# A change to a kernel

A Trainium2 kernel in raw Bass. Each change is traced through the code before it is run; then its result is given, and at the end why.

## The inputs

The reference program's inputs, by name, type and shape:

~~~text
L0_attn_x: float32 [4, 1024, 256]
L0_attn_W0: float32 [256, 256]
L0_attn_A_init: float32 [256, 8]
L0_attn_B_init: float32 [8, 256]
L0_attn_log_lr: float32 [256]
L0_attn_Wq: float32 [256, 256]
L0_attn_Wk: float32 [256, 256]
L0_attn_Wv: float32 [256, 256]
L0_attn_Wo: float32 [256, 256]
L0_attn_Wg: float32 [256, 256]
L0_attn_ln_g: float32 [256]
L0_attn_ln_b: float32 [256]
L0_attn_ls_g: float32 [256]
L0_ffn_gate_w: float32 [16, 256]
L0_ffn_Wg: float32 [16, 512, 256]
L0_ffn_Wu: float32 [16, 512, 256]
L0_ffn_Wd: float32 [16, 256, 512]
L0_ffn_Ws_g: float32 [512, 256]
L0_ffn_Ws_u: float32 [512, 256]
L0_ffn_Ws_d: float32 [256, 512]
L1_attn_gamma: float32 [256]
L1_attn_beta: float32 [256]
L1_attn_Wq: float32 [256, 1024]
L1_attn_Wkv: float32 [256, 2048]
L1_attn_Wo: float32 [1024, 256]
L1_ffn_Wr: float32 [8, 256]
L1_ffn_br: float32 [8]
L1_ffn_Wl1: float32 [8, 256, 1024]
L1_ffn_bl1: float32 [8, 1024]
L1_ffn_Wl2: float32 [8, 512, 256]
L1_ffn_bl2: float32 [8, 256]
L1_ffn_biases_N: float32 [8]
~~~

## The kernel

This version passes the check below. Parts that the changes do not touch are left out, as marked.

~~~python
from contextlib import ExitStack
import numpy as np
import concourse.bass as bass
from concourse import mybir
F32 = mybir.dt.float32
F32R = mybir.dt.float32r
I32 = mybir.dt.int32
U32 = mybir.dt.uint32
ALU = mybir.AluOpType
ACT = mybir.ActivationFunctionType
AX = mybir.AxisListType.X
ds = bass.ds
P = 128
B, T, C = 4, 1024, 256
N = B * T
NT = N // P
KC = C // P
CH = 512
NCH = N // CH
TC = CH // P
# ... lines 21 to 23 left out
CAP = 2 * T // E0
KF = F0 // P
HEADS, DH = 16, 64
INNER = HEADS * DH
PAIRS = HEADS // 2
TB = T // P
QKV = 3 * 2 * DH
SCALE = DH ** -0.5
# ... lines 32 to 35 left out
class Steps:
# ... lines 37 to 47 left out
    def wait(self):
        at = self.base + self.k
        self.eng.wait_ge(self.sem, at if self.turn is None else self.turn * self.per_turn + at)
class Scope:
# ... lines 52 to 54 left out
    def sb(self, name, cols, dt=F32, rows=P):
        return self.ctx.enter_context(self.nc.sbuf_tensor(f"{self.name}_{name}", [rows, cols], dt))
# ... lines 57 to 60 left out
    def sem(self, name):
        self.held.append(self.nc.alloc_semaphore(f"{self.name}_{name}"))
# ... lines 63 to 73 left out
class Norm:
    def __init__(self, s, name):
        self.stats = s.sb(name + "_stats", NT * 6)
        self.mean, self.var, self.rstd, self.t, self.u, self.std = (s.sb(f"{name}_{x}", NT) for x in ("mean", "var", "rstd", "t", "u", "std"))
# ... lines 78 to 106 left out
def normalize(nc, name, d, first):
    with ExitStack() as ctx:
# ... lines 109 to 112 left out
        ident = s.sb("ident", P)
        gate_w = s.sb("gate_w", KC * n_exp)
        gain, off = s.sb("gain", KC), s.sb("off", KC)
        nx, nh = Norm(s, "nx"), Norm(s, "nh")
# ... lines 117 to 137 left out
        with nc.Block() as block:
            @block.sync
            def _(sp):
                sp.dma_start(ident[:, :], d.ident).then_inc(consts, 16)
# ... lines 142 to 158 left out
                if not first:
                    with sp.Fori(0, H) as i:
                        for u in range(2):
                            sp.wait_ge(turned_sb[u], KC * H + KC * (i + 1))
                            for c in range(KC):
                                sp.dma_start(d.hT1[c * P:(c + 1) * P, ds(i * T + u * CH, CH)],
# ... lines 165 to 174 left out
            def _(dve):
                st = Steps(dve, dve_steps)
                if first:
                    for g in range(NCH):
                        dve.wait_ge(x_in[g], 16)
                        for t in range(g * TC, (g + 1) * TC):
                            st.done(dve.bn_stats(nx.stats[:, t * 6:t * 6 + 6], x[:, t * C:(t + 1) * C]))
                else:
                    for g in range(NCH):
                        dve.wait_ge(x_in[g], 16)
                    with dve.Fori(0, H) as i:
                        st.loop(i, 2 * (2 + TC))
                        for u in range(2):
# ... lines 188 to 195 left out
                            for t in range(TC):
                                ins = dve.bn_stats(nx.stats[:, ds(i * (2 * TC * 6) + (u * TC + t) * 6, 6)],
# ... lines 198 to 201 left out
                nx.spread(dve, st)
                nx.invert(dve, st)
                with dve.Fori(0, H) as i:
                    st.loop(i, 2 * 2 * TC)
                    for u in range(2):
                        dve.wait_ge(turned_ps[u], KC * i)
                        dve.wait_ge(stored[u], 16 * i)
                        for t in range(TC):
                            at = i * (2 * TC) + (u * TC + t)
                            ins = dve.tensor_scalar(stage[u][:, t * C:(t + 1) * C], x[:, ds(at * C, C)],
                                                    nx.mean[:, ds(at, 1)], nx.rstd[:, ds(at, 1)], ALU.subtract, ALU.mult)
# ... lines 213 to 215 left out
                        for t in range(TC):
                            at = i * (2 * TC) + (u * TC + t)
                            st.done(dve.bn_stats(nh.stats[:, ds(at * 6, 6)], stage[u][:, t * C:(t + 1) * C]))
# ... lines 219 to 221 left out
                st.done(dve.reciprocal(nx.t[:, :], nx.rstd[:, :]))
                st.wait()
                st.done(dve.tensor_tensor(out=nx.t[:, :], in0=nx.t[:, :], in1=nh.mean[:, :], op=ALU.mult))
                st.done(dve.tensor_tensor(out=nh.rstd[:, :], in0=nx.rstd[:, :], in1=nh.rstd[:, :], op=ALU.mult))
                st.wait()
                st.done(dve.tensor_tensor(out=nh.mean[:, :], in0=nx.t[:, :], in1=nx.mean[:, :], op=ALU.add))
                st.wait()
                with dve.Fori(0, H) as i:
                    st.loop(i, 2 * TC)
                    for u in range(2):
                        dve.wait_ge(turned_ps[u], KC * H + KC * i)
                        dve.wait_ge(stored[u], 16 * H)
                        for t in range(TC):
                            at = i * (2 * TC) + (u * TC + t)
                            st.done(dve.tensor_scalar(stage[u][:, t * C:(t + 1) * C], x[:, ds(at * C, C)],
                                                      nh.mean[:, ds(at, 1)], nh.rstd[:, ds(at, 1)], ALU.subtract, ALU.mult))
# ... lines 238 to 241 left out
            def _(pe):
                pe.wait_ge(consts, 64)
                def turn(i, u, sweep):
                    pe.wait_ge(stage_ready[u], i + 1 + sweep * H)
                    for c in range(KC):
                        pe.wait_ge(turned_sb[u], KC * (i + sweep * H))
                        for t in range(TC):
                            last = pe.transpose(ps[2 * u + c][:, t * P:(t + 1) * P],
                                                stage[u][:, t * C + c * P:t * C + (c + 1) * P], ident[:, :])
# ... lines 251 to 265 left out
            def _(act):
# ... lines 267 to 272 left out
                nx.root(act)
                with act.Fori(0, H) as i:
                    for u in range(2):
                        act.wait_ge(log_ps[u], i)
                        for c in range(KC):
                            act.wait_ge(turned_ps[u], KC * i + c + 1)
                            act.activation(turned[u][:, c * CH:(c + 1) * CH], ps[2 * u + c], ACT.Copy).then_inc(turned_sb[u], 1)
                            if first:
                                act.activation(xT[:, ds(i * (2 * CH) + c * N + u * CH, CH)], ps[2 * u + c], ACT.Copy)
                        act.wait_ge(log_ps[u], i + 1)
                        act.activation(logT[:, ds(i * (2 * CH) + u * CH, CH)], ps[4 + u][0:n_exp, :], ACT.Copy).then_inc(log_sb[u], 1)
                nh.root(act)
                act.wait_ge(consts, 64)
                with act.Fori(0, H) as i:
                    for u in range(2):
                        if not first:
                            act.wait_ge(stored[u], 16 * H + 16 * KC * i)
                        for c in range(KC):
                            act.wait_ge(turned_ps[u], KC * H + KC * i + c + 1)
                            dst = d.hT[:, ds(i * (2 * CH) + c * N + u * CH, CH)] if first else turned[u][:, c * CH:(c + 1) * CH]
                            act.activation(dst, ps[2 * u + c], ACT.Identity, scale=gain[:, c:c + 1], bias=off[:, c:c + 1]).then_inc(turned_sb[u], 1)
def bcast(ap, n):
    return ap.unsqueeze(2).to_broadcast([ap.shape[0], ap.shape[1], n])
def first_layer(nc, d):
    with ExitStack() as ctx:
# ... lines 298 to 303 left out
        pos = s.sb("pos", T)
        ones = s.sb("ones", CH)
        sg, su, sd = s.sb("sg", KC * F0), s.sb("su", KC * F0), s.sb("sd", KF * C)
        ident = s.sb("ident", P)
# ... lines 308 to 310 left out
        work = s.sb("work", T, rows=B * E0)
# ... lines 312 to 334 left out
        with nc.Block() as block:
            @block.sync
            def _(sp):
                sp.dma_start(logT[:, :], d.logT["n0"]).then_inc(router_in, 16)
                sp.dma_start(ident[:, :], d.ident).then_inc(router_in, 16)
                for dst, src in ((a_t, d.w["A"]), (b_t, d.w["B"]), (w0, d.w["W0"]), (wo, d.w["Wo"]), (ls, d.w["ls"]),
                                 (lr_at, d.w["lr"]), (wk, d.w["Wk"]), (wv, d.w["Wv"]), (sg, d.w["Ws_g"]), (su, d.w["Ws_u"]),
                                 (sd, d.w["Ws_d"]), (wq, d.w["Wq"]), (wg, d.w["Wg"]), (pos, d.pos), (row0, d.row0)):
                    sp.dma_start(dst[:, :], src).then_inc(consts, 16)
# ... lines 344 to 356 left out
            def _(pe):
                pe.wait_ge(router_in, 32)
                for t in range(NT):
                    b, j = t // TB, t % TB
                    at = (j * B + b) * E0
                    last = pe.transpose(ps[4][:, at:at + E0], logT[:, t * P:(t + 1) * P], ident[0:E0, 0:E0])
# ... lines 363 to 368 left out
                for j in range(TB):
                    bank = 6 + j // 4
                    last = pe.transpose(ps[bank][0:B * E0, (j % 4) * P:(j % 4 + 1) * P], probs[:, j * B * E0:(j + 1) * B * E0], ident[:, :])
# ... lines 372 to 374 left out
                def project(bank, w, c, rhs, signal):
                    for k in range(KC):
                        last = pe.matmul(bank, w[:, k * C + c * P:k * C + (c + 1) * P], rhs(k), start=k == 0, stop=k == KC - 1)
                    last.then_inc(signal, 1)
                with pe.Fori(0, HB) as i:
                    for u in range(2):
                        g = i * 2 + u
                        def h(k):
                            return d.hT[:, ds(i * T + k * N + u * CH, CH)]
                        def xn(k):
                            return d.xnT[:, ds(i * T + k * N + u * CH, CH)]
                        def up(f):
                            pair = ps[4 + 2 * (f % 2):6 + 2 * (f % 2)]
                            for w, bank in zip((sg, su), pair):
                                for k in range(KC):
                                    last = pe.matmul(bank, w[:, k * F0 + f * P:k * F0 + (f + 1) * P], xn(k), start=k == 0, stop=k == KC - 1)
# ... lines 391 to 431 left out
                pe.transpose(ps[4][:, 0:B * E0], picks_at[:, :], ident[0:B * E0, 0:B * E0])
                pe.transpose(ps[4][:, B * E0:2 * B * E0], picks_w[:, :], ident[0:B * E0, 0:B * E0]).then_inc(picks_ps, 1)
            @block.scalar
            def _(act):
# ... lines 436 to 440 left out
                for j in range(2):
                    act.activation(work[:, j * CH:(j + 1) * CH], ps[6 + j][0:B * E0, :], ACT.Copy).then_inc(rows_sb, 1)
                with act.Fori(0, HB) as i:
                    for u in range(2):
# ... lines 445 to 448 left out
                        for c in range(KC):
                            act.wait_ge(k_ps, 2 * g + c + 1)
                            act.activation(k_sb[c][:, :], ps[c], ACT.Copy).then_inc(k_done, 1)
                        gelu(0)
                        gelu(1)
                        for c in range(KC):
                            act.wait_ge(y_ps, 2 * g + c + 1)
                            act.activation(y_sb[c][:, :], ps[c], ACT.Copy).then_inc(y_done, 1)
# ... lines 457 to 462 left out
                        for j in range(2):
                            act.wait_ge(dn_ps, 2 * g + j + 1)
                            act.activation(z_st[u][:, j * 2 * C:(j + 1) * 2 * C], ps[4 + j], ACT.Copy).then_inc(dn_done, 1)
# ... lines 466 to 468 left out
            def _(dve):
# ... lines 470 to 494 left out
                with dve.Fori(0, HB) as i:
                    st.loop(i, 2 * (2 * 3 + 4 * KC) + KC)
                    for u in range(2):
# ... lines 498 to 501 left out
                        def pick(r):
                            st.done(dve.max(best[:, :], work[:, :]))
                            st.wait()
                            at = i * 32 + (u * 2 + r) * 8
                            dve.tensor_copy(picks_w[:, ds(at, 8)], best[:, :])
# ... lines 507 to 509 left out
                            st.done(dve.tensor_copy(picks_at[:, ds(at, 8)], best_at[:, :]))
# ... lines 511 to 563 left out
def experts(nc, d):
    with ExitStack() as ctx:
        s = Scope(nc, "ex", ctx)
        wg, wu, wd = ([s.sb(f"{n}{u}", w) for u in range(2)] for n, w in (("wg", KC * F0), ("wu", KC * F0), ("wd", KF * C)))
        ident = s.sb("ident", P)
# ... lines 569 to 579 left out
        with nc.Block() as block:
            @block.sync
            def _(sp):
                sp.dma_start(ident[:, :], d.ident).then_inc(consts, 16)
# ... lines 584 to 595 left out
            def _(pool):
                by_expert = d.slot_row[:, :].rearrange("p (b e) -> p b e", b=B)
                def gather(i, u):
                    pool.wait_ge(scattered[u], 16 * B * i)
                    pool.tensor_copy(rows[u][:, :].unsqueeze(2), by_expert[:, :, ds(i * 2 + u, 1)]).then_inc(picked, 1)
# ... lines 601 to 626 left out
            def _(pe):
                def turn(i, u):
# ... lines 629 to 631 left out
                    for c in range(KC):
                        for b in range(B):
                            last = pe.transpose(ps[c][:, b * P:(b + 1) * P], xg[u][:, b * C + c * P:b * C + (c + 1) * P], ident[:, :])
                        last.then_inc(t_ps, 1)
                def expert(i, u, follow):
# ... lines 637 to 639 left out
                    for f in range(KF):
                        pe.wait_ge(hid_done, KF * e + max(f - 1, 0))
                        for w, bank in ((wg[u], ps[2 + 2 * (f % 2)]), (wu[u], ps[3 + 2 * (f % 2)])):
                            for k in range(KC):
                                last = pe.matmul(bank, w[:, k * F0 + f * P:k * F0 + (f + 1) * P], xT[u][k][:, :], start=k == 0, stop=k == KC - 1)
# ... lines 645 to 657 left out
                    expert(i, 0, lambda: turn(i, 1))
                    expert(i, 1, lambda: turn(i + 1, 0))
                expert(HE - 1, 0, lambda: turn(HE - 1, 1))
                expert(HE - 1, 1, lambda: None)
            @block.scalar
            def _(act):
                def turned(e, u):
                    for c in range(KC):
                        act.wait_ge(t_ps, KC * e + c + 1)
                        act.activation(xT[u][c][:, :], ps[c], ACT.Copy).then_inc(xt_done, 1)
                def gelus(e):
                    for f in range(KF):
                        act.wait_ge(ffn_ps, KF * e + f + 1)
                        act.activation(gel[f % 2][:, :], ps[2 + 2 * (f % 2)], ACT.Gelu).then_inc(gel_done, 1)
                turned(0, 0)
                with act.Fori(0, HE - 1) as i:
                    for u in range(2):
                        gelus(i * 2 + u)
                        turned(i * 2 + u + 1, 1 - u)
                gelus(E0 - 2)
                turned(E0 - 1, 1)
                gelus(E0 - 1)
            @block.vector
            def _(dve):
                with dve.Fori(0, HE) as i:
                    for u in range(2):
                        e = i * 2 + u
                        for f in range(KF):
                            dve.wait_ge(gel_done, KF * e + f + 1)
                            dve.tensor_tensor(out=hid[f][:, :], in0=gel[f % 2][:, :], in1=ps[3 + 2 * (f % 2)], op=ALU.mult).then_inc(hid_done, 1)
                        dve.wait_ge(scattered[u], 16 * B * i)
                        for b in range(B):
                            if b % 2 == 0:
                                dve.wait_ge(dn_ps, 2 * e + b // 2 + 1)
                            dve.tensor_scalar(eo[u][:, b * C:(b + 1) * C], ps[6 + b // 2][:, (b % 2) * C:(b % 2 + 1) * C],
                                              d.slot_w[:, ds(b * E0 + e, 1)], None, ALU.mult).then_inc(eo_done, 1)
UNITS = 2 * TB
LAG = 4
QW = 2 * P
BF16 = mybir.dt.bfloat16
def pair_plan(now, follow):
    plan, x = [], 0
    def add(*event):
        plan.append(event)
    def turned_operands(count):
        nonlocal x
        for _ in range(count if follow else 0):
            add("X", x)
# ... lines 706 to 723 stand in the diff
        for n in range(TB):
            add("A", n)
        turned_operands(12)
        for n in range(LAG):
            add("N", n)
# ... lines 729 to 737 stand in the diff
        s = Scope(nc, "at", ctx)
        h = s.sb("h", KC * T)
        w = [s.sb(f"w{u}", KC * QKV) for u in range(2)]
        wo = s.sb("wo", PAIRS * C)
        cos, sin = s.sb("cos", TB * 2 * DH), s.sb("sin", TB * 4 * DH)
        ident = s.sb("ident", P)
        ident_b, mask_b = s.sb("ident_b", P, BF16), s.sb("mask_b", P, BF16)
        mask = s.sb("mask", P)
        t1, t2, rot = ([s.sb(f"{n}{j}", 4 * DH) for j in range(2)] for n in ("t1", "t2", "rot"))
        parts = s.sb("parts", TB * 12 * DH)
        qT = [[s.sb(f"qT{u}{e}", T, F32R) for e in range(2)] for u in range(2)]
        kT = [[[s.sb(f"kT{u}{e}{o}", T, F32R) for o in range(2)] for e in range(2)] for u in range(2)]
        v = [s.sb(f"v{u}", TB * 2 * DH) for u in range(2)]
        p = [s.sb(f"p{j}", T) for j in range(LAG)]
        pT = [[s.sb(f"pT{j}{e}", (j + 1) * 2 * QW) for e in range(2)] for j in range(4)]
        nmax, rsum = s.sb("nmax", UNITS), s.sb("rsum", UNITS)
        oT = s.sb("oT", T)
        y, y_stage = s.sb("y", TB * C), s.sb("y_stage", TB * C)
        ps = s.banks()
        ring = [ps[4], ps[5]]
        def scores(n):
            at = n % 2 * 2 * CH
            return s.all_banks[:, at:at + (n // 2 + 1) * P]
        consts, bf_done = s.sem("consts"), s.sem("bf_done")
        h_in, y_out = s.sem("h_in"), s.sem("y_out")
        w_in = s.sems("w_in")
        qkv_ps, qkv_read, rot_done, hi_done, lo_done = (s.sem(x) for x in ("qkv_ps", "qkv_read", "rot_done", "hi_done", "lo_done"))
        s_ps, max_done, exp_done, inv_done, norm_done = (s.sem(x) for x in ("s_ps", "max_done", "exp_done", "inv_done", "norm_done"))
        full, read = s.sems("full"), s.sems("read")
        o_ps, o_done = s.sem("o_ps"), s.sem("o_done")
        y_staged, y_zero = s.sem("y_staged"), s.sem("y_zero")
        zeros_made, slots_zeroed = s.sem("zeros_made"), s.sem("slots_zeroed")
        ZERO_PARTS = SLOTS * C // (P * TB * C)
        FIRST_PLAN, BOTH, LAST = pair_plan(False, True), pair_plan(True, True), pair_plan(True, False)
        R_FIRST, R_PAIR = FIRST_PLAN[1] // 2, BOTH[1] // 2
        assert LAST[1] == BOTH[1] - 12 and not BOTH[1] % 2 and not FIRST_PLAN[1] % 2
        def run(eng, act_on, end=lambda b: None):
            act_on(FIRST_PLAN[0], -1, -1, 1)
            with eng.Fori(0, B - 1) as b:
                with eng.Fori(0, PAIRS // 2) as i:
                    for u in range(2):
                        act_on(BOTH[0], b * PAIRS + (i * 2 + u), i * 2 + u, u)
                end(b)
            it = (B - 1) * PAIRS
            with eng.Fori(0, PAIRS // 2 - 1) as i:
                for u in range(2):
                    act_on(BOTH[0], i * 2 + (it + u), i * 2 + u, u)
            act_on(BOTH[0], it + PAIRS - 2, PAIRS - 2, 0)
            act_on(LAST[0], it + PAIRS - 1, PAIRS - 1, 1)
            end(B - 1)
        def ring_uses(plan, it):
            return 0 if plan is FIRST_PLAN[0] else it * R_PAIR + R_FIRST
        def part(t, m, o):
            return parts[:, ((t * 4 + m) * 3 + o) * DH:((t * 4 + m) * 3 + o + 2) * DH]
        def tile_parts(t):
            return parts[:, t * 12 * DH:(t + 1) * 12 * DH].rearrange("p (m o c) -> p m o c", m=4, o=3)
        with nc.Block() as block:
            @block.sync
            def _(sp):
                for dst, src in ((ident, d.ident), (mask, d.mask), (wo, d.w["wo1"]), (cos, d.cos), (sin, d.sin)):
                    sp.dma_start(dst[:, :], src).then_inc(consts, 16)
                def open_sequence(b):
                    for c in range(KC):
                        sp.dma_start(h[:, c * T:(c + 1) * T], d.hT1[c * P:(c + 1) * P, ds(b * T, T)]).then_inc(h_in, 16)
                    sp.wait_ge(h_in, (b + 1) * (16 * KC))
                    for u in range(2):
                        sp.dma_start(w[u][:, :], d.w["qkv"][u * P:(u + 1) * P, :]).then_inc(w_in[u], 16)
                def other_weights(b):
                    with sp.Fori(0, PAIRS // 2 - 1) as i:
                        for u in range(2):
                            sp.wait_ge(qkv_ps, (b * PAIRS + (i * 2 + u + 1)) * TB)
                            sp.dma_start(w[u][:, :], d.w["qkv"][ds(i * (2 * P) + (2 + u) * P, P), :]).then_inc(w_in[u], 16)
                def store(b):
                    sp.wait_ge(y_staged, b + 1)
                    sp.dma_start(d.y[ds(b * T, T), :].rearrange("(t p) c -> p t c", p=P), tiles(y_stage[:, :], TB)).then_inc(y_out, 16)
                open_sequence(0)
                sp.wait_ge(zeros_made, 1)
                for j in range(ZERO_PARTS):
                    sp.dma_start(d.xd[j * TB * P:(j + 1) * TB * P, :].rearrange("(p r) c -> p (r c)", p=P), y_stage[:, :]).then_inc(slots_zeroed, 16)
                with sp.Fori(0, B - 1) as b:
                    other_weights(b)
                    sp.wait_ge(qkv_ps, (b + 1) * (PAIRS * TB))
                    open_sequence(b + 1)
                    store(b)
                other_weights(B - 1)
                store(B - 1)
                sp.wait_ge(slots_zeroed, 16 * ZERO_PARTS)
                sp.wait_ge(y_out, 16 * B)
            @block.tensor
            def _(pe):
                pe.wait_ge(consts, 16 * 5)
# ... lines 829 to 836 stand in the diff
                            pe.wait_ge(qkv_read, nx * TB + n)
                            for k in range(KC):
                                last = pe.matmul(ps[7][:, 0:QKV], h[:, k * T + n * P:k * T + (n + 1) * P],
                                                 w[1 - u][:, k * QKV:(k + 1) * QKV], start=k == 0, stop=k == KC - 1)
                            last.then_inc(qkv_ps, 1)
# ... lines 842 to 849 stand in the diff
                            last.then_inc(full[bank], 1)
                        elif kind in "SN":
                            e, t = n % 2, n // 2
                            of, x = (it, u) if kind == "S" else (nx, 1 - u)
                            if kind == "N" and n == 0:
                                for bank in range(2):
                                    pe.wait_ge(read[bank], r + (last_x + 1 - bank) // 2)
                            if plan is not FIRST_PLAN[0] or n >= 2:
                                pe.wait_ge(exp_done, of * UNITS + (n - 1))
                            width = (t + 1) * P
                            for at in range(0, width, CH):
                                to = min(at + CH, width)
                                bank = ps[2 * e + at // CH]
                                pe.matmul(bank[:, 0:to - at], qT[x][e][:, t * P:(t + 1) * P], kT[x][e][0][:, at:to], start=True, stop=False)
                                if to == width:
                                    pe.matmul(bank[:, to - at - P:to - at], ident_b[:, :], mask_b[:, :], start=False, stop=False,
# ... lines 866 to 882 stand in the diff
                            for k in range(2 * (n + 1)):
                                skip = max(0, k * P - n * QW)
                                for e in range(2):
                                    last = pe.matmul(ps[6][e * DH:(e + 1) * DH, skip:QW], v[u][:, (k * 2 + e) * DH:(k * 2 + e + 1) * DH],
# ... lines 887 to 895 stand in the diff
                                                 start=True, stop=True)
                            last.then_inc(full[bank], 1)
                run(pe, act_on)
            @block.scalar
            def _(act):
                act.wait_ge(consts, 16 * 5)
                act.activation(ident_b[:, :], ident[:, :], ACT.Copy).then_inc(bf_done, 1)
# ... lines 903 to 940 stand in the diff
                def act_on(plan, it, pr, u):
                    nx = it + 1
                    def rotate(n):
                        pool.wait_ge(lo_done, nx * TB + max(n - 1, 0))
                        pool.wait_ge(qkv_read, nx * TB + n + 1)
                        pool.tensor_tensor(out=rot[n % 2][:, :], in0=t1[n % 2][:, :], in1=t2[n % 2][:, :], op=ALU.add).then_inc(rot_done, 1)
                    def low(n):
                        pool.wait_ge(hi_done, nx * TB + n + 1)
                        x4 = rot[n % 2][:, :].rearrange("p (m c) -> p m c", m=4)
                        p4 = tile_parts(n)
                        pool.tensor_tensor(out=p4[:, :, 1, :], in0=x4, in1=p4[:, :, 0, :], op=ALU.subtract).then_inc(lo_done, 1)
                    if plan is not LAST[0]:
                        for n in range(TB + 1):
                            if n < TB:
                                rotate(n)
                            if n >= 1:
                                low(n - 1)
                run(pool, act_on)
            @block.vector
            def _(dve):
                dve.wait_ge(consts, 16 * 5)
                dve.memset(y_stage[:, :], 0.0).then_inc(zeros_made, 1)
                dve.memset(y[:, :], 0.0).then_inc(y_zero, 1)
                def end(b):
                    for x in range(2):
                        dve.wait_ge(read[x], (b + 1) * (PAIRS * R_PAIR) + R_FIRST - (6 if isinstance(b, int) else 0))
                    dve.wait_ge(slots_zeroed, 16 * ZERO_PARTS)
                    dve.wait_ge(y_out, b * 16)
                    dve.tensor_copy(y_stage[:, :], y[:, :]).then_inc(y_staged, 1)
                    dve.wait_ge(y_staged, b + 1)
                    dve.memset(y[:, :], 0.0).then_inc(y_zero, 1)
                    dve.wait_ge(y_zero, b + 2)
                def act_on(plan, it, pr, u):
                    r, nx = ring_uses(plan, it), it + 1
                    alone = plan is FIRST_PLAN[0]
                    def invert(of, n):
                        dve.wait_ge(exp_done, of * UNITS + n + 1)
                        dve.reciprocal(rsum[:, n:n + 1], rsum[:, n:n + 1]).then_inc(inv_done, 1)
# ... lines 979 to 989 stand in the diff
                            dve.tensor_reduce(out=nmax[:, n:n + 1], in_=scores(n), axis=AX, op=ALU.max, negate=True).then_inc(max_done, 1)
                            if n >= 2:
                                invert(of, n - 2)
                            elif not alone:
                                invert(it, UNITS - 2 + n)
# ... lines 995 to 1002 stand in the diff
                            dve.tensor_tensor(out=t1[n % 2][:, :].rearrange("p (m e c) -> p m e c", m=2, e=2),
                                              in0=ps[7][:, 0:4 * DH].rearrange("p (m e c) -> p m e c", m=2, e=2),
                                              in1=cos[:, n * 2 * DH:(n + 1) * 2 * DH].rearrange("p (m c) -> p m c", m=2).unsqueeze(2).to_broadcast([P, 2, 2, DH]),
                                              op=ALU.mult)
                            dve.tensor_tensor(out=t2[n % 2][:, :].rearrange("p (m h c) -> p m h c", m=4, h=2),
# ... lines 1008 to 1023 stand in the diff
                run(dve, act_on, end)
def route(nc, d):
    with ExitStack() as ctx:
        s = Scope(nc, "rt", ctx)
        W = NT * E1
        ident, before, ones = s.sb("ident", P), s.sb("before", P), s.sb("ones", P)
        logT = s.sb("logT", N, rows=E1)
        br, bias, rank = s.sb("br", E1), s.sb("bias", E1), s.sb("rank", E1)
        tile_no = s.sb("tile_no", SLOT_TILES)
        xn = s.sb("xn", NT * C)
        sc, bi, w, tmp, slot = (s.sb(n, W) for n in ("sc", "bi", "w", "tmp", "slot"))
        m = [s.sb(f"m{k}", W) for k in range(TOP)]
        both, tot, run_ = s.sb("both", W), s.sb("tot", W), s.sb("run", W)
        line = s.sb("line", W)
        top, sums = s.sb("top", NT), s.sb("sums", NT)
        wk = [s.sb(f"wk{k}", NT) for k in range(TOP)]
        cnt, cnt_i, til, end, off = s.sb("cnt", E1), s.sb("cnt_i", E1, I32), s.sb("til", E1), s.sb("end", E1), s.sb("off", E1)
        eid = [s.sb(f"eid{j}", SLOT_TILES) for j in range(2)]
        slot_f = s.sb("slot_f", TOP * NT)
        ps = s.banks()
        consts, log_in, xn_in = s.sem("consts"), s.sem("log_in"), s.sem("xn_in")
        tok_ps, less_max, expd, masks, counted, steps, slots_done, sent = (s.sem(x) for x in (
            "tok_ps", "less_max", "expd", "masks", "counted", "steps", "slots_done", "sent"))
        def te(ap):
            return ap[:, :].rearrange("p (t e) -> p t e", e=E1)
        def et(ap):
            return ap[:, :].rearrange("p (e t) -> p e t", t=NT)
        def over_t(ap):
            return ap[:, :].unsqueeze(1).to_broadcast([P, NT, E1])
        with nc.Block() as block:
            @block.sync
            def _(sp):
                sp.dma_start(logT[:, :], d.logT["n1"]).then_inc(log_in, 16)
                for dst, src in ((ident, d.ident), (before, d.before), (br, d.w["br"]), (bias, d.w["bias"]), (rank, d.rank), (tile_no, d.tile_no)):
                    sp.dma_start(dst[:, :], src).then_inc(consts, 16)
                sp.dma_start(tiles(xn[:, :], NT), d.xn["n1"].rearrange("(t p) c -> p t c", p=P)).then_inc(xn_in, 16)
                for dst, src in ((d.moe_ident, d.ident), (d.moe_w1, d.w["w1"]), (d.moe_w2, d.w["w2"]), (d.moe_b1, d.w["bl1"]), (d.moe_b2, d.w["bl2"])):
                    sp.dma_start(dst[:, :], src).then_inc(d.moe_in, 16)
            @block.gpsimd
            def _(pool):
                pool.wait_ge(xn_in, 16)
                pool.wait_ge(slots_done, 1)
                for k in range(TOP):
                    for t in range(NT):
                        pool.indirect_dma_start(out=d.xd, out_offset=bass.IndirectOffsetOnAxis(ap=d.tok_slot[:, k * NT + t:k * NT + t + 1], axis=0),
                                                in_=xn[:, t * C:(t + 1) * C], in_offset=None).then_inc(sent, 16)
                pool.wait_ge(sent, 16 * TOP * NT)
            @block.tensor
            def _(pe):
                pe.wait_ge(log_in, 16)
                pe.wait_ge(consts, 16 * 6)
                for t in range(NT):
                    last = pe.transpose(ps[0][:, t * E1:(t + 1) * E1], logT[:, t * P:(t + 1) * P], ident[0:E1, 0:E1])
                last.then_inc(tok_ps, 1)
                pe.wait_ge(masks, 1)
                pe.matmul(ps[1][:, 0:W], before[:, :], both[:, :], start=True, stop=True)
                pe.matmul(ps[2][:, 0:W], ones[:, :], both[:, :], start=True, stop=True).then_inc(counted, 1)
            @block.scalar
            def _(act):
# ... lines 1083 to 1085 left out
            def _(dve):
# ... lines 1087 to 1093 left out
                do(dve.tensor_tensor(out=te(sc), in0=ps[0][:, 0:W].rearrange("p (t e) -> p t e", e=E1), in1=over_t(br), op=ALU.add))
# ... lines 1095 to 1118 left out
                do(dve.tensor_copy(et(tot), ps[2][:, 0:W].rearrange("p (t e) -> p e t", e=E1)))
# ... lines 1120 to 1131 left out
                do(dve.tensor_tensor(out=te(slot), in0=ps[1][:, 0:W].rearrange("p (t e) -> p t e", e=E1),
# ... lines 1133 to 1145 left out
def moe(nc, d):
    with ExitStack() as ctx:
        s = Scope(nc, "moe", ctx)
        w1, w2, b1, b2, ident, consts = d.moe_w1, d.moe_w2, d.moe_b1, d.moe_b2, d.moe_ident, d.moe_in
# ... lines 1150 to 1169 left out
        with nc.Block() as block:
            @block.sync
            def _(sp):
# ... lines 1173 to 1189 left out
            def _(pe):
                pe.wait_ge(consts, 16 * 5)
                def turn(j, u, n):
                    pe.wait_ge(x_in[u], n)
                    pe.wait_ge(xt_done, j)
                    for c in range(KC):
                        last = pe.transpose(ps[5][:, c * P:(c + 1) * P], xs[u][:, c * P:(c + 1) * P], ident[:, :])
                    last.then_inc(xt_ps, 1)
                def step(j, u, first, last_one):
                    e = expert_of(pe, j)
                    def half(o, bank, signal):
                        for k in range(KC):
                            last = pe.matmul(bank, xT[u][:, k * P:(k + 1) * P], w1[:, ds(e * (KC * 2 * H1) + (k * 2 + o) * H1, H1)],
                                             start=k == 0, stop=k == KC - 1)
                        last.then_inc(signal, 1)
                    def turn_hidden(j, u):
                        pe.wait_ge(hid_done, j + 1)
                        pe.wait_ge(ht_done, j)
                        for k in range(KH):
                            last = pe.transpose(ps[4][:, k * P:(k + 1) * P], hid[u][:, k * P:(k + 1) * P], ident[:, :])
# ... lines 1210 to 1235 left out
            def _(act):
                def x_turned(j, u):
                    act.wait_ge(xt_ps, j + 1)
                    act.activation(xT[u][:, :], ps[5][:, 0:C], ACT.Copy).then_inc(xt_done, 1)
                def h_turned(j):
                    act.wait_ge(ht_ps, j + 1)
                    act.activation(hT[:, :], ps[4], ACT.Copy).then_inc(ht_done, 1)
# ... lines 1243 to 1254 left out
            def _(dve):
# ... lines 1256 to 1275 left out
def combine(nc, d):
    with ExitStack() as ctx:
# ... lines 1278 to 1282 left out
        with nc.Block() as block:
            @block.gpsimd
            def _(pool):
                for g in range(NCH):
# ... lines 1287 to 1289 left out
                    for t in range(TC):
                        for k in range(TOP):
                            at = k * NT + g * TC + t
                            pool.indirect_dma_start(out=y[u][k][:, t * C:(t + 1) * C], out_offset=None, in_=d.yd,
                                                    in_offset=bass.IndirectOffsetOnAxis(ap=d.tok_slot[:, at:at + 1], axis=0)).then_inc(gathered[u], 16)
            @block.sync
            def _(sp):
# ... lines 1297 to 1307 left out
            def _(act):
# ... lines 1309 to 1313 left out
            def _(dve):
# ... lines 1315 to 1340 left out
def build(nc, d):
    def scratch(name, shape):
        return nc.dram_tensor(name, shape, F32, kind="Internal").ap()
# ... lines 1344 to 1359 left out
    with ExitStack() as kept:
# ... lines 1361 to 1363 left out
        with ExitStack() as weights:
            k = Scope(nc, "moe_in", weights)
            d.moe_w1, d.moe_w2 = k.sb("w1", E1 * KC * 2 * H1), k.sb("w2", E1 * KH * C)
            d.moe_b1, d.moe_b2, d.moe_ident = k.sb("b1", E1 * 2 * H1), k.sb("b2", E1 * C), k.sb("ident", P)
# ... lines 1368 to 1371 left out
def kernel(**inputs):
# ... lines 1373 to 1383 left out
    w = {
        "A": a0["A_init"].T, "B": a0["B_init"], "W0": cols(a0["W0"]), "Wo": cols(a0["Wo"].T), "ls": every(a0["ls_g"]),
        "lr": cols(a0["log_lr"][:, None]), "Wk": cols(a0["Wk"].T), "Wv": cols(a0["Wv"].T), "Wq": cols(a0["Wq"].T), "Wg": cols(a0["Wg"].T),
        "Ws_g": cols(f0["Ws_g"].T), "Ws_u": cols(f0["Ws_u"].T), "Ws_d": cols(f0["Ws_d"].T),
        "eg": np.concatenate([cols(m.T) for m in f0["Wg"]]), "eu": np.concatenate([cols(m.T) for m in f0["Wu"]]),
        "ed": np.concatenate([cols(m.T) for m in f0["Wd"]]),
# ... lines 1390 to 1394 left out
    w["qkv"] = np.concatenate([cols(np.concatenate([m[:, p * 2 * DH:(p + 1) * 2 * DH] for m in three], 1)) for p in range(PAIRS)])
    freq = (1.0 / 10000.0 ** (np.arange(0, DH, 2, dtype=np.float32) / DH)).astype(np.float32)
    angle = (np.arange(T, dtype=np.float32)[:, None] * freq[None]).astype(np.float64)
    def rotary(lo, hi, heads):
        head = np.concatenate([lo, hi], 1)
        return each([np.concatenate([head * SCALE] * heads + [head] * heads, 1)[t * P:(t + 1) * P] for t in range(TB)]).astype(np.float32)
    tables = {
        "ident": np.eye(P, dtype=np.float32),
        "pos": every((1.0 / (1.0 + 0.1 * np.log(np.arange(1, T + 1, dtype=np.float64)))).astype(np.float32)),
        "row0": (np.arange(B * E0) // E0 * T).astype(np.float32)[:, None],
        "cos": rotary(np.cos(angle), np.cos(angle), 1), "sin": rotary(-np.sin(angle), np.sin(angle), 2),
        "mask": np.triu(np.full((P, P), -3e38, np.float32), 1),
        "before": np.triu(np.ones((P, P), np.float32), 1),
# ... lines 1408 to 1412 left out
    def given(name, a):
        arrays["in_" + name] = a = np.ascontiguousarray(a)
        return nc.dram_tensor("in_" + name, list(a.shape), mybir.dt.from_np(a.dtype), kind="ExternalInput").ap()
# ... lines 1416 to 1418 left out
    d.gate_w = {"n0": given("gate_w", cols(f0["gate_w"].T)), "n1": given("Wr", cols(f1["Wr"].T))}
# ... lines 1420 to 1422 left out
    d.ident, d.pos, d.row0, d.cos, d.sin, d.mask = t["ident"], t["pos"], t["row0"], t["cos"], t["sin"], t["mask"]
    d.before, d.rank, d.tile_no = t["before"], t["rank"], t["tile_no"]
    d.out = nc.dram_tensor("out", [N, C], F32, kind="ExternalOutput").ap()
    build(nc, d)
    r = run_bass_kernel_spmd(nc, [arrays], core_ids=[0])
    return r.results[0]["out"].reshape(B, T, C)
~~~

## The check

Each version is built for the chip and then run in the instruction-level simulator with its race detector on. The run must end, and the outputs must be finite and agree with the reference within bounds. A version can fail by a data race, a semaphore race, a deadlock, NaN or inf, wrong values, a read of memory that it has not written, or a refusal by the build. The simulator fills memory that was never written with NaN and refuses most reads of bytes that still belong to an earlier tile. The race detector takes semaphore waits and drains, with what follows from them, as order. Queue order serves between TensorE's matmuls and transposes, except in the row-tile case below; on another engine it does not order a compute instruction's write after an earlier compute instruction's read, whatever the distance. It also counts as data races, when nothing orders them, two engines on one PSUM bank and 32-partition quadrant, reads included; two matmuls from different row tiles of one tiling mode into one bank and quadrant; and two Pool instructions in which different Q7 cores both read or both write the same 16 partitions, the cores being counted from each operand's start partition. A wait on an engine's compute instruction covers its earlier compute instructions. Most reads of SBUF or PSUM bytes last written under another tensor's name are refused, padding included.

## Change 1, to the kernel above

~~~diff
--- before.py
+++ after.py
@@ -706,18 +706,22 @@
             x += 1
     if now:
         for n in range(LAG, UNITS + LAG):
+            add("T", n - LAG)
             if n < UNITS:
                 add("S", n)
             elif follow:
                 add("N", n - UNITS)
-            add("T", n - LAG)
+            if (n - LAG) // 2 >= 4:
+                add("U", n - LAG)
             if follow and n - LAG < TB:
                 add("A", n - LAG)
+            more = 2 if 9 <= n < 12 or 13 <= n < 16 else 0
+            turned_operands(more // 2)
             if n % 4 == 0 and n > 4:
                 add("V", n // 4 - 2)
             if n % 4 == 2 and n > 6:
                 add("W", n // 4 - 2)
-            turned_operands(2 if 9 <= n < 12 or 13 <= n < 16 else 0)
+            turned_operands(more // 2)
         add("V", 3)
         add("W", 3)
     else:
@@ -729,9 +733,8 @@
     assert x == (12 if follow else 0)
     out, ring = [], 0
     for kind, n in plan:
-        uses = {"T": n // 2 // 4 + 1, "X": 1, "W": 1}.get(kind, 0)
-        out.append((kind, n, list(range(ring, ring + uses))))
-        ring += uses
+        out.append((kind, n, ring))
+        ring += kind in "TUXW"
     return out, ring
 def attention(nc, d):
     with ExitStack() as ctx:
@@ -829,8 +832,8 @@
                 pe.wait_ge(bf_done, 2)
                 def act_on(plan, it, pr, u):
                     r, nx = ring_uses(plan, it), it + 1
-                    last_x = max([us[0] for k_, n_, us in plan if k_ == "X"], default=0) + 1
-                    for kind, n, uses in plan:
+                    last_x = max([at for what, _, at in plan if what == "X"], default=0) + 1
+                    for kind, n, use in plan:
                         if kind == "A":
                             if n == 0:
                                 pe.wait_ge(w_in[1 - u], (it + u) * 8 + 16)
@@ -842,8 +845,8 @@
                         elif kind == "X":
                             m, half = n % 6, n // 6
                             pe.wait_ge(lo_done, nx * TB + 4 * (half + 1))
-                            bank = uses[0] % 2
-                            pe.wait_ge(read[bank], r + uses[0] // 2)
+                            bank = use % 2
+                            pe.wait_ge(read[bank], r + use // 2)
                             for t in range(4):
                                 src = part(4 * half + t, m if m < 2 else 2 + (m - 2) // 2, int(m in (3, 5)))
                                 last = pe.transpose(ring[bank][:, t * P:(t + 1) * P], src, ident[:, :])
@@ -866,17 +869,15 @@
                                               skip_group_check=True)
                                 last = pe.matmul(bank[:, 0:to - at], qT[x][e][:, t * P:(t + 1) * P], kT[x][e][1][:, at:to], start=False, stop=True)
                             last.then_inc(s_ps, 1)
-                        elif kind == "T":
+                        elif kind in "TU":
                             pe.wait_ge(norm_done, it * UNITS + n + 1)
-                            for j, use in enumerate(uses):
-                                bank = use % 2
-                                pe.wait_ge(read[bank], r + use // 2)
-                                for k in range(4 * j, min(4 * j + 4, n // 2 + 1)):
-                                    last = pe.transpose(ring[bank][:, (k - 4 * j) * P:(k - 4 * j + 1) * P],
-                                                        p[n % LAG][:, k * P:(k + 1) * P], ident[:, :])
-                                last.then_inc(full[bank], 1)
+                            bank, k0 = use % 2, 4 * (kind == "U")
+                            pe.wait_ge(read[bank], r + use // 2)
+                            for k in range(k0, min(k0 + 4, n // 2 + 1)):
+                                last = pe.transpose(ring[bank][:, (k - k0) * P:(k - k0 + 1) * P], p[n % LAG][:, k * P:(k + 1) * P], ident[:, :])
+                            last.then_inc(full[bank], 1)
                         elif kind == "V":
-                            before = max(x for k_, n_, us in plan if k_ == "T" and n_ <= 4 * n + 3 for x in us) + 1
+                            before = max(at for what, of, at in plan if what in "TU" and of <= 4 * n + 3) + 1
                             for bank in range(2):
                                 pe.wait_ge(read[bank], r + (before + 1 - bank) // 2)
                             pe.wait_ge(o_done, 4 * it + n)
@@ -887,9 +888,9 @@
                                                      pT[n][e][:, k * QW + skip:(k + 1) * QW], start=k == 0, stop=k == 2 * (n + 1) - 1)
                             last.then_inc(o_ps, 1)
                         elif kind == "W":
-                            bank = uses[0] % 2
+                            bank = use % 2
                             pe.wait_ge(o_done, 4 * it + n + 1)
-                            pe.wait_ge(read[bank], r + uses[0] // 2)
+                            pe.wait_ge(read[bank], r + use // 2)
                             for t in range(2):
                                 last = pe.matmul(ring[bank][:, t * C:(t + 1) * C], oT[:, (2 * n + t) * P:(2 * n + t + 1) * P],
                                                  wo[:, ds(pr * C, C)] if not isinstance(pr, int) else wo[:, pr * C:(pr + 1) * C],
@@ -903,38 +904,45 @@
                 act.activation(mask_b[:, :], mask[:, :], ACT.Copy).then_inc(bf_done, 1)
                 def act_on(plan, it, pr, u):
                     r = ring_uses(plan, it)
+                    def high(n):
+                        act.wait_ge(rot_done, (it + 1) * TB + n + 1)
+                        x4 = rot[n % 2][:, :].rearrange("p (m c) -> p m c", m=4).unsqueeze(2).to_broadcast([P, 4, 2, DH])
+                        act.activation(tile_parts(n)[:, :, 0:3:2, :].bitcast(F32R), x4, ACT.Copy).then_inc(hi_done, 1)
                     def exp(of, n):
                         act.wait_ge(max_done, of * UNITS + n + 1)
                         act.activation(p[n % LAG][:, 0:(n // 2 + 1) * P], scores(n), ACT.Exp, bias=nmax[:, n:n + 1],
                                        accum_out=rsum[:, n:n + 1]).then_inc(exp_done, 1)
-                    late = None
-                    for kind, n, uses in plan:
+                    for kind, n, use in plan:
                         if kind in "SN":
-                            if late is not None:
-                                exp(*late)
-                            late = (it if kind == "S" else it + 1), n
-                        elif kind == "T":
+                            if n >= 1:
+                                exp(it if kind == "S" else it + 1, n - 1)
+                            elif plan is not FIRST_PLAN[0]:
+                                exp(it, UNITS - 1)
+                            if n == TB + LAG and plan is not LAST[0]:
+                                high(TB - 1)
+                        elif kind in "TU":
+                            if plan is LAST[0] and kind == "T" and n == UNITS - LAG:
+                                exp(it, UNITS - 1)
                             quarter, q = n // 4, n // 2 % 2
-                            for j, use in enumerate(uses):
-                                bank = use % 2
-                                k0, k1 = 4 * j, min(4 * j + 4, n // 2 + 1)
-                                act.wait_ge(full[bank], r + use // 2 + 1)
-                                dst = pT[quarter][n % 2][:, k0 * QW:k1 * QW].rearrange("p (k c) -> p k c", c=QW)[:, :, q * P:(q + 1) * P]
-                                act.activation(dst, ring[bank][:, 0:(k1 - k0) * P].rearrange("p (k c) -> p k c", c=P), ACT.Copy).then_inc(read[bank], 1)
-                            if late is not None:
-                                exp(*late)
-                                late = None
+                            bank, k0 = use % 2, 4 * (kind == "U")
+                            k1 = min(k0 + 4, n // 2 + 1)
+                            act.wait_ge(full[bank], r + use // 2 + 1)
+                            dst = pT[quarter][n % 2][:, k0 * QW:k1 * QW].rearrange("p (k c) -> p k c", c=QW)[:, :, q * P:(q + 1) * P]
+                            act.activation(dst, ring[bank][:, 0:(k1 - k0) * P].rearrange("p (k c) -> p k c", c=P), ACT.Copy).then_inc(read[bank], 1)
+                        elif kind == "A":
+                            if n >= 1:
+                                high(n - 1)
+                            if n == TB - 1 and plan is FIRST_PLAN[0]:
+                                high(n)
                         elif kind == "X":
                             m, half = n % 6, n // 6
-                            bank = uses[0] % 2
-                            act.wait_ge(full[bank], r + uses[0] // 2 + 1)
+                            bank = use % 2
+                            act.wait_ge(full[bank], r + use // 2 + 1)
                             dst = qT[1 - u][m] if m < 2 else kT[1 - u][(m - 2) // 2][m % 2]
                             act.activation(dst[:, half * CH:(half + 1) * CH], ring[bank], ACT.Copy).then_inc(read[bank], 1)
                         elif kind == "V":
                             act.wait_ge(o_ps, 4 * it + n + 1)
                             act.activation(oT[:, n * QW:(n + 1) * QW], ps[6][:, 0:QW], ACT.Copy).then_inc(o_done, 1)
-                    if late is not None:
-                        exp(*late)
                 run(act, act_on)
             @block.gpsimd
             def _(pool):
@@ -979,11 +987,7 @@
                         dve.wait_ge(inv_done, of * UNITS + n + 1)
                         buf = p[n % LAG][:, 0:(n // 2 + 1) * P]
                         dve.tensor_scalar(buf, buf, rsum[:, n:n + 1], None, ALU.mult).then_inc(norm_done, 1)
-                    def high(n):
-                        dve.wait_ge(rot_done, nx * TB + n + 1)
-                        x4 = rot[n % 2][:, :].rearrange("p (m c) -> p m c", m=4).unsqueeze(2).to_broadcast([P, 4, 2, DH])
-                        dve.tensor_copy(tile_parts(n)[:, :, 0:3:2, :].bitcast(F32R), x4).then_inc(hi_done, 1)
-                    for kind, n, uses in plan:
+                    for kind, n, use in plan:
                         if kind in "SN":
                             of = it if kind == "S" else nx
                             dve.wait_ge(s_ps, of * UNITS + n + 1)
@@ -995,8 +999,6 @@
                             if n == UNITS - 1 and plan is LAST[0]:
                                 invert(of, n - 1)
                                 invert(of, n)
-                            if n == TB + LAG and plan is not LAST[0]:
-                                high(TB - 1)
                         elif kind == "A":
                             dve.wait_ge(qkv_ps, nx * TB + n + 1)
                             dve.tensor_copy(v[1 - u][:, n * 2 * DH:(n + 1) * 2 * DH], ps[7][:, 4 * DH:6 * DH])
@@ -1008,16 +1010,12 @@
                                               in0=ps[7][:, 0:4 * DH].rearrange("p (m h c) -> p m h c", m=4, h=2)[:, :, ::-1, :],
                                               in1=sin[:, n * 4 * DH:(n + 1) * 4 * DH].rearrange("p (m h c) -> p m h c", m=4, h=2),
                                               op=ALU.mult).then_inc(qkv_read, 1)
-                            if n >= 1:
-                                high(n - 1)
-                            if alone and n == TB - 1:
-                                high(n)
                         elif kind == "W":
-                            bank = uses[0] % 2
+                            bank = use % 2
                             if n == 0:
                                 for x in range(2):
                                     dve.wait_ge(read[x], r)
-                            dve.wait_ge(full[bank], r + uses[0] // 2 + 1)
+                            dve.wait_ge(full[bank], r + use // 2 + 1)
                             part_y = y[:, n * 2 * C:(n + 1) * 2 * C]
                             dve.tensor_tensor(out=part_y, in0=part_y, in1=ring[bank], op=ALU.add).then_inc(read[bank], 1)
                 dve.wait_ge(y_zero, 1)
~~~

### Trace

1. Hunks in order.
 - `pair_plan`: `T` moves ahead of `S`/`N`; a new event `U` follows for units with `n//2 >= 4`; `X` events are split around `V`/`W`. The order of ring uses (banks 4, 5) changes.
 - Ring numbering: one number per T, U, X, W.
 - PE `last_x` and loop header, then X: the list becomes one `use`.
 - PE `TU`, V, W: same transposes, `before` taken over T and U; `full`, `read`, pT.
 - ACT: `high` arrives (rot, parts, `rot_done`, `hi_done`); `exp(n-1)` is issued at S/N n; `late` is gone (p, nmax, rsum, `exp_done`).
 - DVE: `high` and its calls are removed, with the wait on `rot_done`; W uses `use`.

2. Ring totals. BOTH has 16 T, 8 U (units 8..15), 12 X, 4 W, so 40, and R_PAIR is 20. FIRST has 12, so R_FIRST is 6. LAST has 28 = 40 - 12, even, so the assert holds. `end` for the last sequence waits for 6 fewer per bank, and LAST gives 14 = 20 - 6. The X count is 6 steps (9, 10, 11, 13, 14, 15) times 1 + 1 = 12, as asserted.

3. V and the ring. V0 at step 8 comes after T0..T3 (uses 0..3) and T4. `before` is 4, giving `r+2` on both banks. V2 at step 16 needs units up to 11; U11 is at step 15, and the max includes U. All its reads are awaited. U transposes k from 4 to at most 7 into columns 0..511 of one bank, so bounds hold. For pT, U8 writes columns 4*QW to 5*QW of pT[2], whose width is 6*QW. Closed.

4. Can exp overwrite p before its transpose? exp(n-1) at step n writes `p[(n-1) % LAG]`, last used by unit n-5. ACT handled T(n-5) and U(n-5) at step n-1 after waiting on `full`. For exp(15) at N0, unit 11 ended at step 15. In LAST, `exp(it, UNITS - 1)` is issued at T12, after U11. For exp(nx, 0) at N1 (step 17), unit 12's U was at step 16. Closed by `act.wait_ge(full[bank], r + use // 2 + 1)`.

5. Can exp and norm deadlock? T(n-4) on PE at step n needs norm(n-4), which DVE issues at S(n-2) after exp(n-4), issued by ACT at S(n-3). First trip: T0 at step 4 needs norm 0, from N2 of the previous plan, with exp 0 issued at N1. T2 at step 6 needs norm 2, issued at S4 with exp 2 from N3. End: T14 at step 18 needs norm 14, from N0; T15 at step 19 needs norm 15, from N1, with exp 15 issued at N0. In LAST, DVE's inverts 14 and 15 at S15 need exp 15, which ACT issues before reading T12; T12 itself needs norm 12 from S14. No cycle. PE's S(n) needs exps 0..n-2, and exp(n-2) is at ACT's S(n-1). In FIRST, N0 and N1 do not wait on `exp_done`, and N2 needs exp 0, issued at N1.

6. Score banks. Units of one parity share banks 0,1 or 2,3. S(n) waits until exp(n-2) is done, and exp(n-2) itself waited for max(n-2). No reader remains in those banks. Closed.

7. `high` on ACT: the source is rot broadcast to [P, 4, 2, 64], the destination parts slots 0 and 2 with the same shape, both in SBUF. ACT reads and writes SBUF, and the kernel already has ACT write F32R tiles with Copy. high(n) waits `rot_done` for (it+1)*8+n+1. The earlier PE readers of parts are behind ACT's own `full` waits on X, and those transposes waited on `lo_done`, so Pool's earlier `low` is covered. Tile order: high(n-1) at A(n), n = 1..7; high(7) at N0 (n = 16), but X with half 1 needs `lo_done` 8. X6 is the seventh X. Is X6 before n = 16?

8. The number in the guard is `n == TB + LAG`, i.e. S12, not N0: step 7 is corrected. S12 at step 12 precedes X6 at step 13. In FIRST, high(7) follows A7. No deadlock there. Rot reuse: rotate(n) writes rot[n%2] after `lo_done` n-1, so low(n-2), hence high(n-2), is finished. Closed by `pool.wait_ge(lo_done, nx * TB + max(n - 1, 0))`.

9. The removed DVE wait `dve.wait_ge(rot_done, nx * TB + n + 1)` had a second use. What now keeps DVE from overwriting t1 and t2? DVE at A(n) runs, contiguously and with every line printed: `dve.wait_ge(qkv_ps, nx * TB + n + 1)`, the copy into v, the multiply into `t1[n % 2]`, the multiply into `t2[n % 2]` with `.then_inc(qkv_read, 1)`. Pool's rotate(n) reads `t1[n % 2]` and `t2[n % 2]` after `qkv_read` n+1. There are two buffers, so A(n) must follow rotate(n-2).
 Formerly, high(n-2) at the end of A(n-1) waited for `rot_done` n-1, exactly that rotate.

10. FIRST plan, nx = 0, u = 1.
 - A0: DVE writes t1[0], t2[0]; `qkv_read` 1. Pool's rotate(0) becomes ready.
 - A1: PE waits `qkv_read` 1, `qkv_ps` 2; DVE writes t1[1], t2[1]; `qkv_read` 2.
 - A2: PE waits `qkv_read` 2 and gives `qkv_ps` 3. DVE waits `qkv_ps` 3 and writes t1[0].
 PE's A0..A7 wait only on weights, h and `qkv_read`, the latter raised by DVE. No wait on this path leads to Pool's `rot_done` or `lo_done`. ACT waits on `rot_done` in high, but neither DVE nor PE waits on ACT here: no N, S or X event comes before A7 in FIRST. So rotate(0)'s read of t1[0] and A2's write are unordered. The same holds for A3..A7 against rotate(1)..rotate(5).

11. Is it closed in the steady plan? At A(n), step s = n+4, DVE has waited for exp(s-2) at most, issued by ACT at S(s-1). ACT's last high before that is high(n-3), at A(n-2). That covers rotate(n-3), not rotate(n-2). PE's T waits reach only older ring reads in steps 6..8. The steady plan is therefore open too, at A2 for instance.

12. Could engine order or timing close it? Pool and DVE are separate engines; the Trainium skill's architecture overview says they run in parallel and synchronize only through semaphores. A write by one after a read by the other needs a wait chain, and none exists. Whether the values happen to survive does not matter to the race detector.

13. Weighing: ring numbering, exp placement, p reuse, bank use and deadlock all close. The lost ordering of DVE's t1/t2 writes behind Pool's rotate reads is missing on every schedule, and is met in the first plan before any output exists. Stale or mixed rotary values would be a possible consequence, second to the race. The forecast is a data race on t1/t2 in SBUF.

Verdict before the run: it fails with a data race (chance of passing: 4 in 100).

### Result

The version failed with a data race.

~~~text
RaceCondition: Single-core race (core 0)
WRITE(at_t10) without proper synchronization with prior op READ(at_t10) which is Pool instruction #150, but this WRITE is only synchronized with Pool instructions through #148.
Prior Instruction I-7188 :  PL TensorTensor wait:S[at_qkv_read]>=1 out=[dt.float32@at_rot0_set:[[256, 128], [1, 256]]] in=[dt.float32@at_t10_set:[[256, 128], [1, 256]], dt.float32@at_t20_set:[[256, 128], [1, 256]]] op=AluOpType.add  update:S[at_rot_done]++1
Current Instruction I-7555 : DVE TensorTensor out=[dt.float32@at_t10_set:[[256, 128], [1, 256]]] in=[dt.float32@at_ps_set+3584:[[4096, 128], [1, 256]], dt.float32@at_cos_set+256:[[1024, 128], [64, 2], [0, 2], [1, 64]]] op=AluOpType.mult 
~~~

## Trying a fix

Steps 9 and 10 found it: Pool #150 (I-7188, `qkv_read` >= 1) is `rotate(0)` reading `at_t10`; DVE I-7555, with cos offset 256, is A2's write. DVE needs `rot_done` through `rotate(n - 2)`; waiting before A's writes leaves `high` on ACT.

~~~diff
--- before.py
+++ after.py
@@ -1002,4 +1002,5 @@
                         elif kind == "A":
                             dve.wait_ge(qkv_ps, nx * TB + n + 1)
+                            dve.wait_ge(rot_done, nx * TB + max(n - 1, 0))
                             dve.tensor_copy(v[1 - u][:, n * 2 * DH:(n + 1) * 2 * DH], ps[7][:, 4 * DH:6 * DH])
                             dve.tensor_tensor(out=t1[n % 2][:, :].rearrange("p (m e c) -> p m e c", m=2, e=2),
~~~

At A(n) the count `nx * TB + n - 1` covers `rotate(n - 2)`, for both t1 and t2; at A0 and A1, `nx * TB` covers the whole previous pair. The new risk is a cycle: `rotate(n - 2)` needs `low(n - 4)`, hence `high(n - 4)`, which ACT issues at A(n-3), earlier in every plan. Pool raises `rot_done` in its own order. A second race hidden behind this one remains the main doubt. Chance of passing: 88 in 100.

The patched version passed the check.

The run confirms that the added wait removes the race and brings no new one and no deadlock; the patched version was not run on a chip. It cures the fault. A0's count also takes in `rotate(7)`, which only A1 needs, but `exp_done` already carries that order there. DVE gives up only running ahead of `rotate(n - 2)`, and `high` stays on ACT. One line serves t1 and t2, so no other place needs mending.

## Why change 1 failed

The deciding rule is that a write on one engine after a read of the same bytes on another needs a chain of semaphore waits or drains; it comes from the check's race detector. Before the change, `high` on DVE supplied that chain.

A chip would be exposed too. The Trainium skill's architecture overview says engines synchronize only through semaphores, so A2 may overwrite operands that `rotate(0)` is still reading. Whether values would change in practice is not run.

The trace in hindsight. The forecast was right. Step 9 decided it by asking what else the removed `rot_done` wait protected, and step 10 reached the reported pair.

Step 11 is false in part: "That covers rotate(n-3), not rotate(n-2)" fails at A6 and A7. At A6 (step 10 of the plan), PE's T6 is use 8 and waits for three earlier reads plus that of X0 (use 6), which ACT makes after `high(4)`, so `rotate(4)` is covered. At A7, X3 (use 11) comes before it on PE and waits for X2's read (use 9), after `high(5)`. Its example A2 does stand open.

Step 7's "high(7) at N0 (n = 16)" is also false; step 8 gives S12.

The patched version's pass supports steps 2 to 6 and 8 on ring counts, `p` reuse and deadlock, in the simulator only.

To carry over. When a block moves to another engine, list for each wait that leaves with it every later read or write on the old engine that it ordered behind another engine's accesses, and check the first plan, where fewer other waits exist.
